# A change to a kernel

A Trainium2 kernel in raw Bass. Each change is traced through the code before it is run; then its result is given, and at the end why.

## The inputs

The reference program's inputs, by name, type and shape:

~~~text
L0_attn_x: float32 [8, 1024, 256]
L0_attn_Wq: float32 [256, 256]
L0_attn_Wk: float32 [256, 256]
L0_attn_Wv: float32 [256, 256]
L0_attn_Wo: float32 [256, 256]
L0_ffn_col_emb: float32 [16, 256]
L0_ffn_gate_w1: float32 [256, 128]
L0_ffn_gate_b1: float32 [128]
L0_ffn_gate_w2: float32 [128, 16]
L0_ffn_gate_b2: float32 [16]
L0_ffn_W_cols: float32 [16, 256, 64]
L0_ffn_b_cols: float32 [16, 64]
L0_ffn_proj_w: float32 [1024, 256]
L0_ffn_proj_b: float32 [256]
L0_ffn_ln_g: float32 [256]
L0_ffn_ln_b: float32 [256]
~~~

## The kernel

This version passes the check below. Parts that the changes do not touch are left out, as marked.

~~~python
from contextlib import ExitStack
import numpy as np
import concourse.bass as bass
from concourse import mybir
FP32 = mybir.dt.float32
BF16 = mybir.dt.bfloat16
I32 = mybir.dt.int32
U32 = mybir.dt.uint32
ALU = mybir.AluOpType
ACT = mybir.ActivationFunctionType
AX = mybir.AxisListType
P = 128
BATCH, SEQ, DIM = 8, 1024, 256
HEADS = 16
HD = DIM // HEADS
TOK = BATCH * SEQ
TILES = TOK // P
COLS, NEUR, HID = 16, 64, 128
LN_EPS = 1e-5
SIGMOID_MIN = -87.0
MASKED = -3.0e38
NORM2_MIN = 1e-24
GROUP = 512
GT = GROUP // P
VA = HD + 1
QTILES = SEQ // P
UH = 4
UNITS = HEADS // UH
TERMS = ((0, 0), (0, 1), (1, 0), (0, 2), (2, 0), (1, 1))
KROWS = len(TERMS) * HD
SHIFT = KROWS
KALL = KROWS + 3
SLOTS = -(-((TOK + COLS * (P - 1)) // P) // 4) * 4
# ... lines 34 to 40 left out
def wait(eng, sem, value):
    if isinstance(value, int) and value <= 0:
        return
    eng.wait_ge(sem, value)
def settle(eng, passed):
    eng.sem_inc(passed, 1)
# ... lines 47 to 54 left out
def project(nc, d, keep):
    with ExitStack() as ctx:
        sb = lambda n, s, t=FP32: ctx.enter_context(nc.sbuf_tensor("p_" + n, s, t))
        pb = lambda n, s: ctx.enter_context(nc.psum_tensor("p_" + n, s, FP32))
        sem = lambda n: ctx.enter_context(nc.semaphore("p_" + n))
        ident = sb("ident", [P, P])
        w_qk = sb("w_qk", [P, 2, 2 * DIM])
        w_vs = sb("w_vs", [P, 2, DIM + COLS])
        w_g1 = sb("w_g1", [P, 2, HID])
        b_g1 = sb("b_g1", [P, 1])
        w_g2 = sb("w_g2", [P, COLS])
        rope_cos = sb("rope_cos", [P, 2, SEQ])
        rope_sin = sb("rope_sin", [P, 2, SEQ])
        zero_rows = sb("zero_rows", [P, DIM])
        x_in = sb("x_in", [P, 2, GT, DIM])
        xn = sb("xn", [P, 2, GT, DIM])
# ... lines 71 to 77 stand in the diff
        rot = sb("rot", [P, 2, 4, GROUP])
        ra = sb("ra", [P, 2, 4, GROUP])
        parts = sb("parts", [P, 2, 3, 4, GROUP], BF16)
        v_st = sb("v_st", [P, 2, GT, HEADS, VA])
        ps_t = pb("ps_t", [P, 2, GROUP])
        ps_g1 = pb("ps_g1", [P, GROUP])
# ... lines 84 to 96 stand in the diff
        xn_kept = [sem(f"xn_kept{i}") for i in range(2)]
        t_ready = sem("t_ready")
# ... lines 99 to 102 left out
        raw_ready = sem("raw_ready")
        v_ready = sem("v_ready")
        v_read = sem("v_read")
        v_stored = [sem(f"v_stored{i}") for i in range(2)]
# ... lines 107 to 113 stand in the diff
        rest_ready = sem("rest_ready")
        mid_ready = sem("mid_ready")
        low_ready = sem("low_ready")
# ... lines 117 to 123 stand in the diff
                g = 2 * b + slot
# ... lines 125 to 144 stand in the diff
                for i in range(3):
                    dst = d["qk_parts"][i, :, :, bass.ts(g, GROUP)].rearrange("m p t -> p m t")
                    sp.dma_start(dst, parts[:, slot, i, :, :]).then_inc(parts_out[slot], 16)
            def body(b, first, last):
                for slot in range(2):
                    g = 2 * b + slot
                    if not last:
                        wait_apart(sp, xn_ready, g + 1, passed)
                        load_x(b + 1, slot)
                    wait_apart(sp, xn_ready, g + 1, passed)
                    sp.dma_start(keep["xn"][:, bass.ts(g, GT), :], xn[:, slot, :, :]).then_inc(xn_kept[slot], 16)
                    wait_apart(sp, raw_ready, 4 * g + 4, passed)
                    wait_apart(sp, r_ready, g - 1, passed)
                    half = P // 2
                    sp.dma_start(rot[0:half, slot, :, :], raw[half:P, slot, :, :]).then_inc(rot_ready[slot], 16)
                    sp.dma_start(rot[half:P, slot, :, :], raw[0:half, slot, :, :]).then_inc(rot_ready[slot], 16)
                    wait_apart(sp, v_read, 8 * g + 8, passed)
                    sp.dma_start(d["v_aug"][bass.ts(g, GROUP), :].rearrange("(t p) c -> p t c", p=P),
# ... lines 163 to 168 stand in the diff
                sp.wait_ge(xn_kept[slot], 16 * BATCH)
# ... lines 170 to 180 stand in the diff
                wait(pool, xn_ready, g)
# ... lines 182 to 196 stand in the diff
                    nc.gpsimd.tensor_tensor(r4, r4, sin.to_broadcast([P, 2, 2, GROUP]), ALU.mult).then_inc(b_ready, 1)
            over_batches(pool, body)
        @block.vector
        def _(dve):
# ... lines 201 to 215 stand in the diff
                wait(dve, t_ready, g - 1)
                wait(dve, xn_kept[slot], 16 * b)
                for t in range(GT):
                    ins = nc.vector.tensor_scalar(xn[:, slot, t, :], x_in[:, slot, t, :], mv[:, t, 0:1],
                                                  rstd[:, t:t + 1], ALU.subtract, ALU.mult)
                ins.then_inc(xn_ready, 1)
            def rotary(b, slot):
# ... lines 223 to 228 stand in the diff
                g = 2 * b + slot
                wait(dve, high_ready, g + 1)
                nc.vector.tensor_tensor(ra[:, slot, :, :], ra[:, slot, :, :], parts[:, slot, 0, :, :],
                                        ALU.subtract).then_inc(rest_ready, 1)
            def low(b, slot):
                g = 2 * b + slot
                wait(dve, mid_ready, g + 1)
                nc.vector.tensor_tensor(parts[:, slot, 2, :, :], ra[:, slot, :, :], parts[:, slot, 1, :, :],
# ... lines 237 to 243 stand in the diff
                    before = not (first and slot == 0)
# ... lines 245 to 249 left out
                    if after:
# ... lines 251 to 268 stand in the diff
                                          ps_g2[:, 0:GT * COLS].rearrange("p (t c) -> p t c", c=COLS)).then_inc(z_read, 1)
# ... lines 270 to 272 left out
            rotary(BATCH - 1, 1)
# ... lines 274 to 276 left out
        def _(act):
            def evacuate_x(b, slot):
                g = 2 * b + slot
                wait(act, t_ready, g + 1)
                wait(act, v_ready, GT * (g - 1))
                wait(act, g1_ready, g - 1)
                nc.scalar.activation(x_t[:, slot, :, :], ps_t[:, :, :], ACT.Copy).then_inc(xt_ready, 1)
            def high(b, slot):
# ... lines 285 to 287 left out
                nc.scalar.activation(parts[:, slot, 0, :, :], ra[:, slot, :, :], ACT.Copy).then_inc(high_ready, 1)
            def mid(b, slot):
                g = 2 * b + slot
# ... lines 291 to 297 stand in the diff
                    before = not (first and slot == 0)
                    wait(act, g1_ready, g + 1)
# ... lines 300 to 305 stand in the diff
                        nc.scalar.activation(raw[:, slot, m, :], ps_qk[:, m % 2, :], ACT.Copy).then_inc(raw_ready, 1)
                    if before:
                        high(*group_before(b, slot))
                    for m in range(2, 4):
                        wait(act, qk_ready, 4 * g + m + 1)
# ... lines 311 to 316 stand in the diff
            high(BATCH - 1, 1)
            mid(BATCH - 1, 1)
        @block.tensor
        def _(pe):
            def transposes(b, slot):
# ... lines 322 to 324 left out
                for t in range(GT):
                    for k in range(2):
# ... lines 327 to 333 stand in the diff
                    g = 2 * b + slot
                    wait(pe, xt_ready, g + 1)
                    wait(pe, hid_ready, g)
                    for k in range(2):
# ... lines 338 to 343 stand in the diff
                            ins = nc.tensor.matmul(ps_qk[:, m % 2, :], w_qk[:, k, m * P:(m + 1) * P],
                                                   x_t[:, slot, k, :], start=(k == 0), stop=(k == 1))
# ... lines 346 to 351 stand in the diff
                            ins = nc.tensor.matmul(ps_v[:, t % 2, 0:DIM + COLS], x_t[:, slot, k, t * P:(t + 1) * P],
                                                   w_vs[:, k, :], start=(k == 0), stop=(k == 1))
# ... lines 354 to 359 stand in the diff
                    ins.then_inc(g2_ready, 1)
            over_batches(pe, body)
def route(nc, d, keep):
    with ExitStack() as ctx:
        sb = lambda n, s, t=FP32: ctx.enter_context(nc.sbuf_tensor("r_" + n, s, t))
        pb = lambda n, s: ctx.enter_context(nc.psum_tensor("r_" + n, s, FP32))
# ... lines 366 to 381 stand in the diff
        pick = sb("pick", TC)
        pick_bf = sb("pick_bf", TC, BF16)
        esum = sb("esum", [P, TILES])
# ... lines 385 to 388 left out
        place = sb("place", TC)
        place_f = sb("place_f", [P, TILES])
        tile_cmp = sb("tile_cmp", [P, SLOTS, COLS])
        tile_col = sb("tile_col", [P, SLOTS])
        ps_before = pb("ps_before", [P, TILES * COLS])
        ps_total = pb("ps_total", [P, TILES * COLS])
        loaded = sem("loaded")
# ... lines 396 to 403 stand in the diff
        counted = sem("counted")
        step = sem("step")
        placed = sem("placed")
# ... lines 407 to 430 stand in the diff
            nc.scalar.activation(ez[:, :, :], lg[:, :, :], ACT.Exp, scale=-1.0).then_inc(gate_exp, 1)
            act.wait_ge(shifted, 1)
# ... lines 433 to 439 stand in the diff
                for i in range(2):
                    ins = nc.tensor.matmul(ps[:, i * 512:(i + 1) * 512], weights[:, :], flat[:, i * 512:(i + 1) * 512],
                                           start=True, stop=True)
            ins.then_inc(counted, 1)
        @block.vector
        def _(dve):
            chain = [0]
            def link(ins):
                chain[0] += 1
                ins.then_inc(step, 1)
                dve.wait_ge(step, chain[0])
# ... lines 451 to 472 stand in the diff
            link(v.tensor_tensor(pick[:, :, :], lg[:, :, :], per_tok(top), ALU.is_equal))
            link(v.tensor_tensor(pick[:, :, :], pick[:, :, :], per_col(col_rank[:, :]), ALU.mult))
            link(v.reduce_max(top[:, :], pick[:, :, :], AX.X))
            link(v.tensor_tensor(pick[:, :, :], pick[:, :, :], per_tok(top), ALU.is_equal))
# ... lines 477 to 484 left out
            count, padded, base, end, zero, first = (small[:, i, :] for i in range(6))
# ... lines 486 to 500 left out
            v.tensor_copy(keep["place"][:, :], place_f[:, :]).then_inc(placed, 1)
# ... lines 502 to 505 left out
def attend(nc, d, keep):
    with ExitStack() as ctx:
        sb = lambda n, s, t=FP32: ctx.enter_context(nc.sbuf_tensor("a_" + n, s, t))
        pb = lambda n, s: ctx.enter_context(nc.psum_tensor("a_" + n, s, FP32))
        sem = lambda n: ctx.enter_context(nc.semaphore("a_" + n))
        RING = UNITS
        BANK = 512
        q_ops = sb("q_ops", [P, RING, UH, SEQ], BF16)
        k_ops = sb("k_ops", [P, RING, UH, SEQ], BF16)
# ... lines 515 to 519 left out
        ident = sb("ident", [P, P], BF16)
# ... lines 521 to 527 left out
        MAX_BANKS, EXP_BANKS = 4, 3
        ps_max = pb("ps_max", [P, MAX_BANKS * BANK])
        ps_exp = pb("ps_exp", [P, EXP_BANKS, BANK])
# ... lines 531 to 536 stand in the diff
        o_clear = sem("o_clear")
# ... lines 538 to 592 left out
        def _(sp):
# ... lines 594 to 609 left out
            def send_rows(r, slot, items, sent):
                wait_apart(sp, maxed, items, passed)
                sp.dma_start(d["max_rows"][slot], max_rows[0:3 * UH * QTILES, slot, :]).then_inc(max_sent[slot], 16)
                wait_apart(sp, max_sent[slot], 16 * sent, passed)
                src = d["max_rows"][slot].rearrange("(a h) q -> a (h q)", a=3)
                sp.dma_start(q_ops[SHIFT:KALL, r, :, :].rearrange("a h q -> a (h q)"), src).then_inc(max_in[r], 16)
            for r in range(3):
                load_ops(0, r)
            def body(b, u, first, last):
                n = UNITS * b + u
                if not (last and u >= 1):
                    wait_apart(sp, s_ready, NPIECE * n, passed)
                    wait_apart(sp, pv_done, NGROUP * n, passed)
# ... lines 623 to 629 left out
            sp.dma_start(proj_b[:, :], d["proj_b"].unsqueeze(0).to_broadcast([P, DIM])).then_inc(bias_in, 16)
            send_rows(0, 0, LEAD, 1)
            in_slots(sp, body)
            store_o(BATCH - 1, UNITS - 1)
            for i in range(2):
# ... lines 635 to 646 stand in the diff
                                    pattern=[[1, P]], channel_multiplier=-1).then_inc(set_up, 1)
            nc.gpsimd.affine_select(out=ident[:, :], in_=ident[:, :], compare_op=ALU.not_equal, fill=1.0, base=0,
                                    pattern=[[1, P]], channel_multiplier=-1).then_inc(set_up, 1)
            def split_max(n, slot, items):
                STEPS = 3
# ... lines 652 to 654 left out
                nc.gpsimd.tensor_scalar(rest, row_max[:, slot, :], -1.0, None, ALU.mult).then_inc(split_step, 1)
                wait(pool, split_step, STEPS * n + 1)
                for i in range(2):
# ... lines 658 to 661 left out
                    wait(pool, split_step, STEPS * n + i + 2)
                settle(pool, passed)
                nc.gpsimd.tensor_copy(mp[:, 2, :], rest).then_inc(split, 1)
            def scatter(t0, t1):
# ... lines 666 to 676 stand in the diff
                n = UNITS * b + u
                if slot_flags(b, u, last)[0]:
                    split_max(n + 2, u % 2, LEAD + PER_SLOT * n + PER_SLOT)
                share = TILES // (UNITS * BATCH)
                rows = keep["xn"][:, bass.ts(n, share), :]
                nc.gpsimd.tensor_tensor(rows, rows, proj_b[:, :].unsqueeze(1).to_broadcast([P, share, DIM]),
                                        ALU.add).then_inc(biased, 1)
            in_slots(pool, body)
# ... lines 685 to 691 stand in the diff
                if item == TURN:
                    if sent:
                        wait(dve, *sent)
                    nc.vector.tensor_copy(max_rows[0:3 * UH * QTILES, slot, :],
                                          ps.bitcast(BF16)[0:3 * UH * QTILES, 0:P]).then_inc(maxed, 1)
# ... lines 697 to 743 left out
        def _(pe):
# ... lines 745 to 784 left out
            def plan(items, carry):
# ... lines 786 to 821 left out
                while i < NPIECE or im < len(items) or iv < len(values):
# ... lines 823 to 844 left out
                    else:
# ... lines 846 to 848 left out
                        if values[iv][0] == 0:
# ... lines 850 to 856 stand in the diff
                unit = at // len(MTILES)
# ... lines 858 to 862 left out
            def body(b, u, first, last):
# ... lines 864 to 866 left out
                for kind, what in plan(items, not (first and u == 0)):
# ... lines 868 to 874 left out
                    else:
                        if items[what] == TURN:
                            wait(pe, split, n + 2)
                        elif what == 0:
# ... lines 879 to 884 stand in the diff
def columns(nc, d, keep):
    with ExitStack() as ctx:
        sb = lambda n, s, t=FP32: ctx.enter_context(nc.sbuf_tensor("c_" + n, s, t))
        pb = lambda n, s: ctx.enter_context(nc.psum_tensor("c_" + n, s, FP32))
        sem = lambda n: ctx.enter_context(nc.semaphore("c_" + n))
        QUAD = 4
        QUADS = SLOTS // QUAD
        ident = sb("ident", [P, P])
        sums = sb("sums", [P, HEADS * TOK // P])
        w_up = sb("w_up", [P, COLS, 2, NEUR])
        w_down = sb("w_down", [NEUR, COLS, DIM + 1])
# ... lines 896 to 902 stand in the diff
        ps_up = pb("ps_up", [P, 2, 512])
# ... lines 904 to 908 left out
        passed = sem("passed")
        xs_in = [sem(f"xs_in{i}") for i in range(2)]
# ... lines 911 to 916 stand in the diff
        y_copied = sem("y_copied")
# ... lines 918 to 922 left out
        def column_of(eng, t):
            return eng.value_load(keep["tile_col"][0:1, bass.ds(t, 1)], min_val=0, max_val=COLS - 1)
        @block.sync
        def _(sp):
# ... lines 927 to 929 left out
            sp.dma_start(ident[:, :], d["ident"]).then_inc(consts_in, 16)
            load_quad(0, 0)
            sp.dma_start(w_up[:, :, :, :], d["w_up"].rearrange("c p k n -> p c k n")).then_inc(consts_in, 16)
            sp.dma_start(w_down[:, :, :], d["w_down"].rearrange("c p n -> p c n")).then_inc(consts_in, 16)
            load_quad(0, 1)
            sp.dma_start(sums[:, :], d["heads_t"][:, HD, :].rearrange("h (c t) -> h c t", c=P // HEADS)).then_inc(sums_in, 16)
            sp.wait_ge(inverted, 1)
            sp.dma_start(d["inv_sum"].rearrange("h (c t) -> h c t", c=P // HEADS), sums[:, :]).then_inc(sums_out, 16)
            def body(p, first, last):
                for s in range(2):
                    if not last:
                        wait_apart(sp, turned, QUAD * (2 * p + s + 1), passed)
                        load_quad(p + 1, s)
                    wait_apart(sp, y_copied, QUAD * (2 * p + s + 1), passed)
# ... lines 944 to 950 left out
        def _(dve):
            dve.wait_ge(consts_in, 16 * N_CONSTS)
# ... lines 953 to 967 stand in the diff
            over_tiles(dve, body)
        @block.scalar
        def _(act):
            def copy_y(p, r):
                t = 2 * QUAD * p + r
                wait(act, y_ready, t + 1)
                wait(act, y_out[r // QUAD], 16 * p)
                nc.scalar.activation(y[:, r // QUAD, r % QUAD, :], ps_y[:, r % 2, 0:DIM], ACT.Copy).then_inc(y_copied, 1)
# ... lines 976 to 985 stand in the diff
            copy_y(QUADS // 2 - 1, 2 * QUAD - 1)
        @block.tensor
        def _(pe):
            def turn(p, r):
# ... lines 990 to 992 left out
                for k in range(2):
                    ins = nc.tensor.transpose(ps_t[:, r % 2, k * P:(k + 1) * P],
# ... lines 995 to 1005 stand in the diff
            def body(p, r, first, last):
# ... lines 1007 to 1013 stand in the diff
                    ins = nc.tensor.matmul(ps_up[0:NEUR, r % 2, 0:P],
                                           w_tile[:, r % 2, k, :], xs_t[:, r % 2, k, :], start=(k == 0), stop=(k == 1))
                ins.then_inc(up_ready, 1)
                if not (first and r == 0):
# ... lines 1018 to 1020 left out
def combine(nc, d, keep):
    with ExitStack() as ctx:
        sb = lambda n, s, t=FP32: ctx.enter_context(nc.sbuf_tensor("o_" + n, s, t))
        pb = lambda n, s: ctx.enter_context(nc.psum_tensor("o_" + n, s, FP32))
        sem = lambda n: ctx.enter_context(nc.semaphore("o_" + n))
        RING = 4
# ... lines 1027 to 1029 left out
        ident = sb("ident", [P, P])
# ... lines 1031 to 1035 left out
        ones = sb("ones", [P, P], BF16)
        neg_half = sb("neg_half", [P, GT])
# ... lines 1038 to 1044 left out
        mv = sb("mv", [P, 2, GT, 2])
        neg_mean = sb("neg_mean", [P, 2, GT])
        rstd = sb("rstd", [P, 2, GT])
        ps = pb("ps", [P, 2, GT * DIM])
        place = sb("place", [P, 2, GT], U32)
        passed = sem("passed")
        consts_in = sem("consts_in")
        placed = sem("placed")
        set_up = sem("set_up")
# ... lines 1054 to 1059 left out
        mv_done = sem("mv_done")
# ... lines 1061 to 1063 left out
        rstd_done = sem("rstd_done")
# ... lines 1065 to 1114 left out
                nc.gpsimd.tensor_copy(place[:, r % 2, :], keep["place"][:, bass.ts(g, GT)]).then_inc(placed, 1)
# ... lines 1116 to 1155 left out
        def _(dve):
# ... lines 1157 to 1190 left out
            def body(c, r, first, last):
# ... lines 1192 to 1196 left out
                for t in range(SHARE):
                    ins = nc.vector.scalar_tensor_tensor(out=cen[:, slot, t, :], in0=cen[:, slot, t, :],
# ... lines 1199 to 1209 left out
        def _(pe):
# ... lines 1211 to 1213 left out
            def body(c, r, first, last):
# ... lines 1215 to 1217 left out
                for t in range(GT):
# ... lines 1219 to 1223 left out
                    for k in range(2):
                        ins = nc.tensor.matmul(out, heads[:, r, k, toks], w_o[:, k, :], start=False, stop=(k == 1))
                ins.then_inc(ps_ready, 1)
            over_groups(pe, body)
def build(nc, d, phases=None):
# ... lines 1229 to 1237 left out
    with ExitStack() as ctx:
        sb = lambda n, s, t=FP32: ctx.enter_context(nc.sbuf_tensor(n, s, t))
        keep = {
            "xn": sb("keep_xn", [P, TILES, DIM]),
            "weight": sb("keep_weight", [P, TILES]),
            "place": sb("keep_place", [P, TILES], U32),
            "tile_col": sb("keep_tile_col", [P, SLOTS], I32),
# ... lines 1245 to 1251 stand in the diff
            route(nc, d, keep)
        if phases != 1:
            attend(nc, d, keep)
# ... lines 1255 to 1257 left out
def host_layout(x):
# ... lines 1259 to 1263 left out
    cos = np.cos(freqs)[:, rows].T.astype(f)
    sin = np.sin(freqs)[:, rows].T.astype(f) * np.where(np.arange(P) < P // 2, f(-1), f(1))[:, None]
    scale = np.array([1.0 / np.sqrt(HD), 1.0], f)[None, :, None]
    c = np.ascontiguousarray
    return {
# ... lines 1269 to 1275 stand in the diff
        "w_down": c(np.concatenate([x["L0_ffn_proj_w"].reshape(COLS, NEUR, DIM),
                                    x["L0_ffn_b_cols"].reshape(COLS, NEUR, 1)], axis=2)),
# ... lines 1278 to 1296 left out
~~~

## The check

Each version is built for the chip and then run in the instruction-level simulator with its race detector on. The run must end, and the outputs must be finite and agree with the reference within bounds. A version can fail by a data race, a semaphore race, a deadlock, NaN or inf, wrong values, a read of memory that it has not written, or a refusal by the build. The simulator fills memory that was never written with NaN and refuses most reads of bytes that still belong to an earlier tile.

## Change 1, to the kernel above

~~~diff
--- before.py
+++ after.py
@@ -71,7 +71,10 @@
         stats = sb("stats", [P, GT, 6])
         mv = sb("mv", [P, GT, 2])
         rstd = sb("rstd", [P, GT])
-        neg_half = sb("neg_half", [P, GT])
+        sq = sb("sq", [P, GT])
+        neg_half = sb("neg_half", [P, COLS])
+        ones = sb("ones", [P, P])
+        emb_sq = sb("emb_sq", [P, 2, COLS])
         x_t = sb("x_t", [P, 2, 2, GROUP])
         hid = sb("hid", [P, 2, GROUP])
         raw = sb("raw", [P, 2, 4, GROUP])
@@ -84,13 +87,14 @@
         ps_qk = pb("ps_qk", [P, 2, GROUP])
         ps_v = pb("ps_v", [P, 2, GROUP])
         ps_g2 = pb("ps_g2", [P, GROUP])
-        weights_in = sem("weights_in")
+        router_in = sem("router_in")
+        qk_in = sem("qk_in")
+        rest_in = sem("rest_in")
         x_loaded = [sem(f"x_loaded{i}") for i in range(2)]
         consts_set = sem("consts_set")
-        zeros_out = sem("zeros_out")
+        zeros_out = [sem(f"zeros_out{i}") for i in range(2)]
         stats_done = sem("stats_done")
         mv_done = sem("mv_done")
-        mv_kept = sem("mv_kept")
         var_eps = sem("var_eps")
         rstd_done = sem("rstd_done")
         xn_ready = sem("xn_ready")
@@ -107,7 +111,14 @@
         g2_ready = sem("g2_ready")
         z_read = sem("z_read")
         rot_ready = [sem(f"rot_ready{i}") for i in range(2)]
+        norm_step = sem("norm_step")
+        normed = sem("normed")
+        emb_squared = sem("emb_squared")
+        emb_ready = sem("emb_ready")
+        emb_summed = sem("emb_summed")
+        emb_normed = sem("emb_normed")
         a_ready = sem("a_ready")
+        ak_ready = sem("ak_ready")
         b_ready = sem("b_ready")
         r_ready = sem("r_ready")
         high_ready = sem("high_ready")
@@ -117,7 +128,8 @@
         passed = sem("passed")
         parts_out = [sem(f"parts_out{i}") for i in range(2)]
         block = ctx.enter_context(nc.Block())
-        N_WEIGHTS = 10
+        ROUTER_DMAS, QK_DMAS, REST_DMAS = 3, 2, 5
+        ZERO_TILES = SLOTS // (TOK // GROUP)
         @block.sync
         def _(sp):
             def load_x(b, slot):
@@ -125,20 +137,18 @@
                 src = d["x"][bass.ts(g, GROUP), :].rearrange("(t p) c -> p t c", p=P)
                 sp.dma_start(x_in[:, slot, :, :], src).then_inc(x_loaded[slot], 16)
             load_x(0, 0)
-            sp.dma_start(ident[:, :], d["ident"]).then_inc(weights_in, 16)
-            sp.dma_start(w_g1[:, :, :], d["gate_w1"].rearrange("(k p) n -> p k n", p=P)).then_inc(weights_in, 16)
-            sp.dma_start(b_g1[:, :], d["gate_b1"].unsqueeze(1)).then_inc(weights_in, 16)
-            sp.dma_start(w_qk[:, :, 0:DIM], d["wq_t"].rearrange("(k p) n -> p k n", p=P)).then_inc(weights_in, 16)
-            sp.dma_start(w_qk[:, :, DIM:2 * DIM], d["wk_t"].rearrange("(k p) n -> p k n", p=P)).then_inc(weights_in, 16)
+            sp.dma_start(ident[:, :], d["ident"]).then_inc(router_in, 16)
+            sp.dma_start(w_g1[:, :, :], d["gate_w1"].rearrange("(k p) n -> p k n", p=P)).then_inc(router_in, 16)
+            sp.dma_start(b_g1[:, :], d["gate_b1"].unsqueeze(1)).then_inc(router_in, 16)
+            sp.dma_start(w_qk[:, :, 0:DIM], d["wq_t"].rearrange("(k p) n -> p k n", p=P)).then_inc(qk_in, 16)
+            sp.dma_start(w_qk[:, :, DIM:2 * DIM], d["wk_t"].rearrange("(k p) n -> p k n", p=P)).then_inc(qk_in, 16)
             load_x(0, 1)
-            sp.dma_start(w_vs[:, :, 0:DIM], d["wv_t"].rearrange("(k p) n -> p k n", p=P)).then_inc(weights_in, 16)
-            sp.dma_start(w_vs[:, :, DIM:DIM + COLS], d["cemb_t"].rearrange("(k p) n -> p k n", p=P)).then_inc(weights_in, 16)
-            sp.dma_start(w_g2[:, :], d["gate_w2"]).then_inc(weights_in, 16)
-            sp.dma_start(rope_cos[:, :, :], d["rope_cos"]).then_inc(weights_in, 16)
-            sp.dma_start(rope_sin[:, :, :], d["rope_sin"]).then_inc(weights_in, 16)
-            sp.wait_ge(consts_set, 3)
-            sp.dma_start(d["sorted_x"].rearrange("(t p) c -> p t c", p=P),
-                         zero_rows[:, :].unsqueeze(1).to_broadcast([P, SLOTS, DIM])).then_inc(zeros_out, 16)
+            sp.dma_start(w_vs[:, :, 0:DIM], d["wv_t"].rearrange("(k p) n -> p k n", p=P)).then_inc(rest_in, 16)
+            sp.dma_start(w_vs[:, :, DIM:DIM + COLS], d["cemb_t"].rearrange("(k p) n -> p k n", p=P)).then_inc(rest_in, 16)
+            sp.dma_start(w_g2[:, :], d["gate_w2"]).then_inc(rest_in, 16)
+            sp.dma_start(rope_cos[:, :, :], d["rope_cos"]).then_inc(rest_in, 16)
+            sp.dma_start(rope_sin[:, :, :], d["rope_sin"]).then_inc(rest_in, 16)
+            sp.wait_ge(consts_set, 4)
             def store_parts(b, slot):
                 g = 2 * b + slot
                 wait_apart(sp, low_ready, g + 1, passed)
@@ -163,6 +173,8 @@
                                  v_st[:, slot, :, :, :].rearrange("p t h e -> p t (h e)")).then_inc(v_stored[slot], 16)
                     if not (first and slot == 0):
                         store_parts(*group_before(b, slot))
+                    sp.dma_start(d["sorted_x"][bass.ts(g, ZERO_TILES * P), :].rearrange("(t p) c -> p t c", p=P),
+                                 zero_rows[:, :].unsqueeze(1).to_broadcast([P, ZERO_TILES, DIM])).then_inc(zeros_out[slot], 16)
             over_batches(sp, body)
             store_parts(BATCH - 1, 1)
             for slot in range(2):
@@ -170,11 +182,12 @@
                 sp.wait_ge(rot_ready[slot], 32 * BATCH)
                 sp.wait_ge(v_stored[slot], 16 * BATCH)
                 sp.wait_ge(parts_out[slot], 48 * BATCH)
-            sp.wait_ge(zeros_out, 16)
+                sp.wait_ge(zeros_out[slot], 16 * BATCH)
         @block.gpsimd
         def _(pool):
             pool.memset(zero_rows[:, :], 0.0).then_inc(consts_set, 1)
             pool.memset(neg_half[:, :], -0.5).then_inc(consts_set, 1)
+            pool.memset(ones[:, :], 1.0).then_inc(consts_set, 1)
             pool.memset(v_st[:, :, :, :, :], 1.0).then_inc(consts_set, 1)
             def inverse_std(g):
                 wait(pool, mv_done, GT * g + GT)
@@ -182,15 +195,37 @@
                 settle(pool, passed)
                 nc.gpsimd.tensor_scalar(rstd[:, :], mv[:, :, 1], LN_EPS, None, ALU.add).then_inc(var_eps, 1)
                 wait(pool, var_eps, g + 1)
-                nc.gpsimd.tensor_tensor(rstd[:, :], rstd[:, :], neg_half[:, :], ALU.pow).then_inc(rstd_done, 1)
-            pool.wait_ge(consts_set, 3)
+                nc.gpsimd.tensor_tensor(rstd[:, :], rstd[:, :], neg_half[:, 0:GT], ALU.pow).then_inc(rstd_done, 1)
+            def inverse_norm(g):
+                STEPS = 3
+                wait(pool, rstd_done, g + 1)
+                wait(pool, normed, g)
+                nc.gpsimd.tensor_tensor(sq[:, :], rstd[:, :], rstd[:, :], ALU.mult).then_inc(norm_step, 1)
+                wait(pool, norm_step, STEPS * g + 1)
+                nc.gpsimd.tensor_tensor(sq[:, :], sq[:, :], mv[:, :, 1], ALU.mult).then_inc(norm_step, 1)
+                wait(pool, norm_step, STEPS * g + 2)
+                settle(pool, passed)
+                nc.gpsimd.tensor_scalar(sq[:, :], sq[:, :], float(DIM), NORM2_MIN, ALU.mult, ALU.max).then_inc(norm_step, 1)
+                wait(pool, norm_step, STEPS * g + 3)
+                nc.gpsimd.tensor_tensor(keep["t_norm"][:, bass.ts(g, GT)], sq[:, :], neg_half[:, 0:GT],
+                                        ALU.pow).then_inc(normed, 1)
+            pool.wait_ge(consts_set, 4)
             inverse_std(0)
-            pool.wait_ge(weights_in, 16 * N_WEIGHTS)
+            inverse_norm(0)
+            pool.wait_ge(emb_summed, 1)
+            nc.gpsimd.tensor_tensor(keep["c_norm"][:, :], keep["c_norm"][:, :], neg_half[:, :], ALU.pow).then_inc(emb_normed, 1)
+            pool.wait_ge(rest_in, 16 * REST_DMAS)
             def body(b, first, last):
                 for slot in range(2):
                     g = 2 * b + slot
                     if not (last and slot == 1):
                         inverse_std(g + 1)
+                        inverse_norm(g + 1)
+                    wait(pool, raw_ready, 4 * g + 4)
+                    wait(pool, low_ready, g - 1)
+                    cos = rope_cos[:, 1, slot * GROUP:(slot + 1) * GROUP].unsqueeze(1)
+                    nc.gpsimd.tensor_tensor(ra[:, slot, 2:4, :], raw[:, slot, 2:4, :], cos.to_broadcast([P, 2, GROUP]),
+                                            ALU.mult).then_inc(ak_ready, 1)
                     wait(pool, rot_ready[slot], 32 * b + 32)
                     sin = rope_sin[:, :, slot * GROUP:(slot + 1) * GROUP].unsqueeze(2)
                     r4 = rot[:, slot, :, :].rearrange("p (w m) t -> p w m t", w=2)
@@ -201,15 +236,13 @@
             def norm_stats(b, slot):
                 g = 2 * b + slot
                 wait(dve, x_loaded[slot], 16 * b + 16)
-                wait(dve, rstd_done, g)
+                wait(dve, normed, g)
                 for t in range(GT):
                     nc.vector.bn_stats(stats[:, t, :], x_in[:, slot, t, :]).then_inc(stats_done, 1)
                 for t in range(GT):
                     wait(dve, stats_done, GT * g + t + 1)
                     settle(dve, passed)
                     nc.vector.bn_aggr(mv[:, t, :], stats[:, t, :]).then_inc(mv_done, 1)
-                wait(dve, mv_done, GT * g + GT)
-                nc.vector.tensor_copy(keep["mv"][:, bass.ts(g, GT), :], mv[:, :, :]).then_inc(mv_kept, 1)
             def normalise(b, slot):
                 g = 2 * b + slot
                 wait(dve, rstd_done, g + 1)
@@ -223,6 +256,7 @@
                 g = 2 * b + slot
                 wait(dve, b_ready, g + 1)
                 wait(dve, a_ready, g + 1)
+                wait(dve, ak_ready, g + 1)
                 nc.vector.tensor_tensor(ra[:, slot, :, :], ra[:, slot, :, :], rot[:, slot, :, :],
                                         ALU.add).then_inc(r_ready, 1)
             def rest(b, slot):
@@ -237,7 +271,11 @@
                                         ALU.subtract).then_inc(low_ready, 1)
             norm_stats(0, 0)
             normalise(0, 0)
-            dve.wait_ge(weights_in, 16 * N_WEIGHTS)
+            dve.wait_ge(rest_in, 16 * REST_DMAS)
+            emb = w_vs[:, :, DIM:DIM + COLS]
+            nc.vector.tensor_tensor(emb_sq[:, :, :], emb, emb, ALU.mult).then_inc(emb_squared, 1)
+            dve.wait_ge(emb_ready, 1)
+            nc.vector.tensor_scalar_max(keep["c_norm"][:, :], ps_g2[:, 0:COLS], NORM2_MIN).then_inc(emb_summed, 1)
             def body(b, first, last):
                 for slot in range(2):
                     g = 2 * b + slot
@@ -251,18 +289,10 @@
                         normalise(*group_after(b, slot))
                     if before:
                         rest(*group_before(b, slot))
-                    wait(dve, v_stored[slot], 16 * b)
-                    for t in range(GT):
-                        wait(dve, v_ready, GT * g + t + 1)
-                        ps = ps_v[:, t % 2, :]
-                        nc.vector.tensor_copy(v_st[:, slot, t, :, 0:HD],
-                                              ps[:, 0:DIM].rearrange("p (h e) -> p h e", e=HD)).then_inc(v_read, 1)
-                        nc.vector.tensor_copy(keep["sim"][:, GT * g + t, :], ps[:, DIM:DIM + COLS]).then_inc(v_read, 1)
                     wait(dve, raw_ready, 4 * g + 4)
                     wait(dve, low_ready, g - 1)
-                    cos = rope_cos[:, :, slot * GROUP:(slot + 1) * GROUP].unsqueeze(2)
-                    four = lambda a: a[:, slot, :, :].rearrange("p (w m) t -> p w m t", w=2)
-                    nc.vector.tensor_tensor(four(ra), four(raw), cos.to_broadcast([P, 2, 2, GROUP]),
+                    cos = rope_cos[:, 0, slot * GROUP:(slot + 1) * GROUP].unsqueeze(1)
+                    nc.vector.tensor_tensor(ra[:, slot, 0:2, :], raw[:, slot, 0:2, :], cos.to_broadcast([P, 2, GROUP]),
                                             ALU.mult).then_inc(a_ready, 1)
                     wait(dve, g2_ready, g + 1)
                     nc.vector.tensor_copy(keep["z"][:, bass.ts(g, GT), :],
@@ -291,7 +321,8 @@
                 wait(act, rest_ready, g + 1)
                 nc.scalar.activation(parts[:, slot, 1, :, :], ra[:, slot, :, :], ACT.Copy).then_inc(mid_ready, 1)
             evacuate_x(0, 0)
-            act.wait_ge(weights_in, 16 * N_WEIGHTS)
+            act.wait_ge(router_in, 16 * ROUTER_DMAS)
+            act.wait_ge(consts_set, 4)
             def body(b, first, last):
                 for slot in range(2):
                     g = 2 * b + slot
@@ -300,6 +331,7 @@
                     wait(act, g2_ready, g - 1)
                     nc.scalar.activation(hid[:, slot, :], ps_g1[:, :], ACT.Gelu, bias=b_g1[:, 0:1]).then_inc(hid_ready, 1)
                     wait(act, a_ready, g - 1)
+                    wait(act, ak_ready, g - 1)
                     wait(act, rot_ready[slot], 32 * b)
                     for m in range(2):
                         wait(act, qk_ready, 4 * g + m + 1)
@@ -311,6 +343,14 @@
                         nc.scalar.activation(raw[:, slot, m, :], ps_qk[:, m % 2, :], ACT.Copy).then_inc(raw_ready, 1)
                     if not (last and slot == 1):
                         evacuate_x(*group_after(b, slot))
+                    wait(act, v_stored[slot], 16 * b)
+                    for t in range(GT):
+                        wait(act, v_ready, GT * g + t + 1)
+                        ps = ps_v[:, t % 2, :]
+                        nc.scalar.activation(v_st[:, slot, t, :, 0:HD],
+                                             ps[:, 0:DIM].rearrange("p (h e) -> p h e", e=HD), ACT.Copy).then_inc(v_read, 1)
+                        nc.scalar.activation(keep["sim"][:, GT * g + t, :], ps[:, DIM:DIM + COLS],
+                                             ACT.Copy).then_inc(v_read, 1)
                     if before:
                         mid(*group_before(b, slot))
             over_batches(act, body)
@@ -327,7 +367,7 @@
                         ins = nc.tensor.transpose(ps_t[:, k, t * P:(t + 1) * P],
                                                   xn[:, slot, t, k * P:(k + 1) * P], ident[:, :])
                 ins.then_inc(t_ready, 1)
-            pe.wait_ge(weights_in, 16 * N_WEIGHTS)
+            pe.wait_ge(router_in, 16 * ROUTER_DMAS)
             transposes(0, 0)
             def body(b, first, last):
                 for slot in range(2):
@@ -338,6 +378,8 @@
                         ins = nc.tensor.matmul(ps_g1[:, :], w_g1[:, k, :], x_t[:, slot, k, :],
                                                start=(k == 0), stop=(k == 1))
                     ins.then_inc(g1_ready, 1)
+                    if first and slot == 0:
+                        pe.wait_ge(qk_in, 16 * QK_DMAS)
                     for m in range(4):
                         wait(pe, raw_ready, 4 * g + m - 1)
                         for k in range(2):
@@ -346,6 +388,13 @@
                         ins.then_inc(qk_ready, 1)
                     if not (last and slot == 1):
                         transposes(*group_after(b, slot))
+                    if first and slot == 0:
+                        pe.wait_ge(rest_in, 16 * REST_DMAS)
+                        pe.wait_ge(emb_squared, 1)
+                        for k in range(2):
+                            ins = nc.tensor.matmul(ps_g2[:, 0:COLS], ones[:, :], emb_sq[:, k, :],
+                                                   start=(k == 0), stop=(k == 1))
+                        ins.then_inc(emb_ready, 1)
                     for t in range(GT):
                         wait(pe, v_read, 2 * (GT * g + t - 1))
                         for k in range(2):
@@ -354,6 +403,8 @@
                         ins.then_inc(v_ready, 1)
                     wait(pe, hid_ready, g + 1)
                     wait(pe, z_read, g)
+                    if first and slot == 0:
+                        pe.wait_ge(emb_summed, 1)
                     for t in range(GT):
                         ins = nc.tensor.matmul(ps_g2[:, t * COLS:(t + 1) * COLS], hid[:, slot, t * P:(t + 1) * P],
                                                w_g2[:, :], start=True, stop=True)
@@ -366,16 +417,11 @@
         sem = lambda n: ctx.enter_context(nc.semaphore("r_" + n))
         TC = [P, TILES, COLS]
         CT = [P, COLS, TILES]
-        cemb = sb("cemb", [P, COLS, DIM])
         b_g2 = sb("b_g2", [P, COLS])
         col_rank = sb("col_rank", [P, COLS])
         tile_start = sb("tile_start", [P, SLOTS])
         before = sb("before", [P, P], BF16)
         ones = sb("ones", [P, P], BF16)
-        half_neg = sb("half_neg", [P, TILES])
-        c_norm = sb("c_norm", [P, COLS])
-        t_norm = sb("t_norm", [P, TILES])
-        rstd = sb("rstd", [P, TILES])
         lg = sb("lg", TC)
         ez = sb("ez", TC)
         top = sb("top", [P, TILES])
@@ -396,8 +442,6 @@
         set_up = sem("set_up")
         bias_in = sem("bias_in")
         gate_exp = sem("gate_exp")
-        norm_sq = sem("norm_sq")
-        norms = sem("norms")
         shifted = sem("shifted")
         soft_exp = sem("soft_exp")
         picked = sem("picked")
@@ -407,24 +451,16 @@
         block = ctx.enter_context(nc.Block())
         @block.sync
         def _(sp):
-            sp.dma_start(cemb[:, :, :], d["col_emb"].unsqueeze(0).to_broadcast([P, COLS, DIM])).then_inc(loaded, 16)
             sp.dma_start(b_g2[:, :], d["gate_b2"].unsqueeze(0).to_broadcast([P, COLS])).then_inc(loaded, 16)
             sp.dma_start(col_rank[:, :], d["col_rank"].unsqueeze(0).to_broadcast([P, COLS])).then_inc(loaded, 16)
             sp.dma_start(tile_start[:, :], d["tile_start"].unsqueeze(0).to_broadcast([P, SLOTS])).then_inc(loaded, 16)
         @block.gpsimd
         def _(pool):
             pool.memset(ones[:, :], 1.0).then_inc(set_up, 1)
-            pool.memset(half_neg[:, :], -0.5).then_inc(set_up, 1)
             pool.memset(before[:, :], 1.0).then_inc(set_up, 1)
-            pool.wait_ge(set_up, 3)
+            pool.wait_ge(set_up, 2)
             nc.gpsimd.affine_select(out=before[:, :], in_=before[:, :], compare_op=ALU.is_gt, fill=0.0, base=0,
                                     pattern=[[1, P]], channel_multiplier=-1).then_inc(set_up, 1)
-            nc.gpsimd.tensor_scalar(rstd[:, :], keep["mv"][:, :, 1], LN_EPS, None, ALU.add).then_inc(norms, 1)
-            pool.wait_ge(norms, 1)
-            nc.gpsimd.tensor_tensor(rstd[:, :], rstd[:, :], half_neg[:, :], ALU.pow).then_inc(norms, 1)
-            pool.wait_ge(norm_sq, 1)
-            nc.gpsimd.tensor_tensor(t_norm[:, :], t_norm[:, :], half_neg[:, :], ALU.pow).then_inc(norms, 1)
-            nc.gpsimd.tensor_tensor(c_norm[:, :], c_norm[:, :], half_neg[:, 0:COLS], ALU.pow).then_inc(norms, 1)
         @block.scalar
         def _(act):
             act.wait_ge(bias_in, 1)
@@ -433,7 +469,7 @@
             nc.scalar.activation(ez[:, :, :], place[:, :, :], ACT.Exp).then_inc(soft_exp, 1)
         @block.tensor
         def _(pe):
-            pe.wait_ge(set_up, 4)
+            pe.wait_ge(set_up, 3)
             pe.wait_ge(picked, 1)
             flat = pick_bf[:, :, :].rearrange("p t c -> p (t c)")
             for weights, ps in ((before, ps_before), (ones, ps_total)):
@@ -451,22 +487,14 @@
             v = nc.vector
             per_tok = lambda a: a[:, :].unsqueeze(2).to_broadcast(TC)
             per_col = lambda a: a.unsqueeze(1).to_broadcast(TC)
-            dve.wait_ge(loaded, 16 * 4)
+            dve.wait_ge(loaded, 16 * 3)
             link(v.tensor_tensor(lg[:, :, :], keep["z"][:, :, :], per_col(b_g2[:, :]), ALU.add))
             v.tensor_scalar_max(lg[:, :, :], lg[:, :, :], SIGMOID_MIN).then_inc(bias_in, 1)
-            link(v.tensor_tensor(cemb[:, :, :], cemb[:, :, :], cemb[:, :, :], ALU.mult))
-            link(v.reduce_sum(c_norm[:, :], cemb[:, :, :], AX.X))
-            link(v.tensor_scalar_max(c_norm[:, :], c_norm[:, :], NORM2_MIN))
-            dve.wait_ge(norms, 2)
-            link(v.tensor_tensor(t_norm[:, :], rstd[:, :], rstd[:, :], ALU.mult))
-            link(v.tensor_tensor(t_norm[:, :], t_norm[:, :], keep["mv"][:, :, 1], ALU.mult))
-            v.tensor_scalar(t_norm[:, :], t_norm[:, :], float(DIM), NORM2_MIN, ALU.mult, ALU.max).then_inc(norm_sq, 1)
             dve.wait_ge(gate_exp, 1)
             link(v.tensor_scalar_add(ez[:, :, :], ez[:, :, :], 1.0))
             link(v.reciprocal(lg[:, :, :], ez[:, :, :]))
-            dve.wait_ge(norms, 4)
-            link(v.tensor_tensor(place[:, :, :], keep["sim"][:, :, :], per_tok(t_norm), ALU.mult))
-            link(v.tensor_tensor(place[:, :, :], place[:, :, :], per_col(c_norm[:, :]), ALU.mult))
+            link(v.tensor_tensor(place[:, :, :], keep["sim"][:, :, :], per_tok(keep["t_norm"]), ALU.mult))
+            link(v.tensor_tensor(place[:, :, :], place[:, :, :], per_col(keep["c_norm"][:, :]), ALU.mult))
             link(v.tensor_tensor(lg[:, :, :], lg[:, :, :], place[:, :, :], ALU.add))
             link(v.reduce_max(top[:, :], lg[:, :, :], AX.X))
             v.tensor_tensor(place[:, :, :], lg[:, :, :], per_tok(top), ALU.subtract).then_inc(shifted, 1)
@@ -531,6 +559,7 @@
         ps_o = pb("ps_o", [P, BANK])
         passed = sem("passed")
         set_up = sem("set_up")
+        ones_set = sem("ones_set")
         scattered = sem("scattered")
         bias_in = sem("bias_in")
         biased = sem("biased")
@@ -635,12 +664,10 @@
                 sp.wait_ge(o_stored[i], 16 * UH * UNITS * BATCH // 2)
         @block.gpsimd
         def _(pool):
-            pool.memset(k_ops[SHIFT:KALL, :, :, :], 1.0).then_inc(set_up, 1)
-            pool.wait_ge(set_up, 1)
             pool.memset(future_t[:, :], 0.0).then_inc(set_up, 1)
             pool.memset(future[:, :], 0.0).then_inc(set_up, 1)
             pool.memset(ident[:, :], 0.0).then_inc(set_up, 1)
-            pool.wait_ge(set_up, 4)
+            pool.wait_ge(set_up, 3)
             nc.gpsimd.affine_select(out=future[:, SEQ - P:SEQ], in_=future[:, SEQ - P:SEQ], compare_op=ALU.is_ge,
                                     fill=MASKED, base=0, pattern=[[-1, P]], channel_multiplier=1).then_inc(set_up, 1)
             nc.gpsimd.affine_select(out=future_t[:, :], in_=future_t[:, :], compare_op=ALU.is_ge, fill=MASKED, base=0,
@@ -666,11 +693,12 @@
                 for t in range(t0, t1):
                     pool.indirect_dma_start(d["sorted_x"], bass.IndirectOffsetOnAxis(ap=keep["place"][:, t:t + 1], axis=0),
                                             keep["xn"][:, t, :], None).then_inc(scattered, 16)
-            scatter(0, 20)
+            scatter(0, 10)
+            pool.memset(k_ops[SHIFT:KALL, :, :, :], 1.0).then_inc(ones_set, 1)
             split_max(0, 0, len(MTILES))
-            scatter(20, 40)
+            scatter(10, 30)
             split_max(1, 1, 2 * len(MTILES))
-            scatter(40, TILES)
+            scatter(30, TILES)
             pool.wait_ge(scattered, 16 * TILES)
             pool.wait_ge(bias_in, 16)
             def body(b, u, first, last):
@@ -685,7 +713,7 @@
         @block.vector
         def _(dve):
             nc.vector.memset(ps_o[:, :], 0.0).then_inc(o_clear, 1)
-            dve.wait_ge(set_up, 7)
+            dve.wait_ge(set_up, 6)
             def max_item(at, ring, item, slot, sent=None):
                 wait(dve, scored, at + 1)
                 ps = max_banks(item)
@@ -850,7 +878,7 @@
                             val_end[values[iv][1]] = now
                         iv += 1
                 return order
-            pe.wait_ge(set_up, 7)
+            pe.wait_ge(set_up, 6)
             pe.wait_ge(o_clear, 1)
             for at in range(LEAD):
                 item = TURN if at == LEAD - 1 else MTILES[at % len(MTILES)]
@@ -879,6 +907,7 @@
                             wait(pe, ops_in[(u + 2) % RING], 16 * OPS_DMAS * (b + 1 + (u + 2) // UNITS))
                         back = (back_first if first else back_later)[u, what] if with_tiles else 1
                         max_item(LEAD + PER_SLOT * n + what, back, items[what], (u + 2) % RING, (u + 1) % 2)
+            pe.wait_ge(ones_set, 1)
             in_slots(pe, body)
             for gi in range(NGROUP - CARRY, NGROUP):
                 value_group(UNITS * BATCH - 1, UNITS - 1, gi)
@@ -896,7 +925,7 @@
         xs = sb("xs", [P, 2, QUAD, DIM])
         xs_t = sb("xs_t", [P, 2, 2, P])
         w_tile = sb("w_tile", [P, 2, 2, NEUR])
-        bias = sb("bias", [NEUR, 2])
+        w_out = sb("w_out", [NEUR, 2, DIM + 1])
         act_t = sb("act_t", [NEUR, 2, P])
         y = sb("y", [P, 2, QUAD, DIM])
         ps_t = pb("ps_t", [P, 2, 512])
@@ -911,6 +940,7 @@
         turned = sem("turned")
         xt_ready = sem("xt_ready")
         chosen = sem("chosen")
+        out_chosen = sem("out_chosen")
         up_ready = sem("up_ready")
         act_ready = sem("act_ready")
         y_ready = sem("y_ready")
@@ -953,15 +983,15 @@
             def body(p, r, first, last):
                 t = 2 * QUAD * p + r
                 col = column_of(dve, t)
-                wait(dve, act_ready, t - 1)
+                wait(dve, up_ready, t - 1)
                 nc.vector.tensor_copy(w_tile[:, r % 2, :, :], w_up[:, bass.ds(col, 1), :, :].rearrange(
                     "p a k n -> p (a k) n")).then_inc(chosen, 1)
-                nc.vector.tensor_copy(bias[:, r % 2:r % 2 + 1], w_down[:, bass.ds(col, 1), DIM:DIM + 1].rearrange(
-                    "p a n -> p (a n)")).then_inc(chosen, 1)
                 wait(dve, turned, t + 1)
-                wait(dve, up_ready, t - 1)
                 nc.vector.tensor_copy(xs_t[:, r % 2, :, :].rearrange("p k t -> p (k t)"),
                                       ps_t[:, r % 2, 0:2 * P]).then_inc(xt_ready, 1)
+                wait(dve, y_ready, t - 1)
+                nc.vector.tensor_copy(w_out[:, r % 2, :], w_down[:, bass.ds(col, 1), :].rearrange(
+                    "p a n -> p (a n)")).then_inc(out_chosen, 1)
                 if first and r == QUAD:
                     dve.wait_ge(sums_in, 16)
                     nc.vector.reciprocal(sums[:, :], sums[:, :]).then_inc(inverted, 1)
@@ -976,10 +1006,10 @@
             def body(p, r, first, last):
                 t = 2 * QUAD * p + r
                 wait(act, up_ready, t + 1)
-                wait(act, chosen, 2 * t + 2)
+                wait(act, out_chosen, t + 1)
                 wait(act, y_ready, t - 1)
                 nc.scalar.activation(act_t[:, r % 2, :], ps_up[0:NEUR, r % 2, 0:P], ACT.Gelu,
-                                     bias=bias[:, r % 2:r % 2 + 1]).then_inc(act_ready, 1)
+                                     bias=w_out[:, r % 2, DIM:DIM + 1]).then_inc(act_ready, 1)
                 if not (first and r == 0):
                     copy_y(*((p, r - 1) if r else (p - 1, 2 * QUAD - 1)))
             over_tiles(act, body)
@@ -995,11 +1025,10 @@
                                               xs[:, r // QUAD, r % QUAD, k * P:(k + 1) * P], ident[:, :])
                 ins.then_inc(turned, 1)
             def down(t, r):
-                col = column_of(pe, t)
                 wait(pe, act_ready, t + 1)
                 wait(pe, y_copied, t - 1)
                 nc.tensor.matmul(ps_y[:, r % 2, 0:DIM], act_t[:, r % 2, :],
-                                 w_down[:, bass.ds(col, 1), 0:DIM].rearrange("p a n -> p (a n)"),
+                                 w_out[:, r % 2, 0:DIM],
                                  start=True, stop=True).then_inc(y_ready, 1)
             pe.wait_ge(consts_in, 16 * N_CONSTS)
             turn(0, 0)
@@ -1007,7 +1036,7 @@
                 t = 2 * QUAD * p + r
                 if not (last and r == 2 * QUAD - 1):
                     turn(p + (r + 1) // (2 * QUAD), (r + 1) % (2 * QUAD))
-                wait(pe, chosen, 2 * t + 2)
+                wait(pe, chosen, t + 1)
                 wait(pe, xt_ready, t + 1)
                 wait(pe, act_ready, t - 1)
                 for k in range(2):
@@ -1245,7 +1274,8 @@
         }
         with ExitStack() as early:
             sb2 = lambda n, s: early.enter_context(nc.sbuf_tensor(n, s, FP32))
-            keep["mv"] = sb2("keep_mv", [P, TILES, 2])
+            keep["t_norm"] = sb2("keep_t_norm", [P, TILES])
+            keep["c_norm"] = sb2("keep_c_norm", [P, COLS])
             keep["sim"] = sb2("keep_sim", [P, TILES, COLS])
             keep["z"] = sb2("keep_z", [P, TILES, COLS])
             project(nc, d, keep)
@@ -1269,7 +1299,7 @@
         "x": c(x["L0_attn_x"].reshape(TOK, DIM)),
         "wq_t": c(x["L0_attn_Wq"][order].T), "wk_t": c(x["L0_attn_Wk"][order].T),
         "wv_t": c(x["L0_attn_Wv"].T), "wo_t": c(x["L0_attn_Wo"].T),
-        "col_emb": c(x["L0_ffn_col_emb"]), "cemb_t": c(x["L0_ffn_col_emb"].T),
+        "cemb_t": c(x["L0_ffn_col_emb"].T),
         "gate_w1": c(x["L0_ffn_gate_w1"]), "gate_b1": c(x["L0_ffn_gate_b1"]),
         "gate_w2": c(x["L0_ffn_gate_w2"]), "gate_b2": c(x["L0_ffn_gate_b2"]),
         "w_up": c(x["L0_ffn_W_cols"].reshape(COLS, 2, P, NEUR).transpose(0, 2, 1, 3)),
~~~

### Trace

1. Hunks in order.
- Project buffers: `sq`, wider `neg_half` [P, COLS], `ones` [P, P], `emb_sq`.
- Project semaphores: `weights_in` becomes `router_in`/`qk_in`/`rest_in`; `zeros_out` becomes a pair; `mv_kept` goes; `normed`, `norm_step`, `emb_*` and `ak_ready` arrive.
- SP: weight DMAs split 3/2/5; `consts_set` target 4; the zero fill of `sorted_x` split by group.
- Pool: memset of `ones`, `inverse_norm`, `c_norm` power, K half of the cosine product into `ra[:, slot, 2:4]`.
- DVE: `norm_stats` waits on `normed`; `emb_sq` and the PSUM read into `keep["c_norm"]` before the loop; V evacuation leaves; cosine keeps `0:2`.
- ACT: V evacuation arrives, with `ak_ready` and `consts_set` waits.
- PE: split weight waits, a ones-matmul into `ps_g2[:, 0:COLS]`, a wait on `emb_summed`.
- Route: norm work removed; `set_up` 4 to 3; `loaded` 4 to 3 DMAs.
- Attend: `k_ops` ones get `ones_set`; `set_up` 7 to 6; scatter split 10/30.
- Columns: `w_out` replaces `bias`, with `out_chosen`.
- Build/host: `keep["mv"]` becomes `t_norm`/`c_norm`; `col_emb` dropped.

2. Does project still fit per partition? SLOTS is 80. Weights through `w_g2`: 512+4096+2176+1024+4+64 = 7876. Rope 16384 gives 24260; `zero_rows` 1024 gives 25284; `x_in` and `xn` 16384 give 41668. `stats`, `mv`, `rstd`, `sq`, `neg_half`, `ones`, `emb_sq`: 96+32+16+16+64+512+128 = 864, giving 42532. `x_t` 8192 and `hid` 4096 give 54820. `raw`, `rot`, `ra` 49152 give 103972. `parts` 24576 and `v_st` 8704 give 137252. Keep: 65536+256+256+320+256+64+4096+4096 = 74880, giving 212132. The Trainium skill's SBUF page puts usable space near 208 KiB, about 212,800 bytes. About 700 bytes remain, which covers rounding of the few small tensors.

3. Do the split counts match? `router_in` receives `ident`, `w_g1`, `b_g1`: 48. `qk_in` receives 32. `rest_in` receives `w_vs` twice, `w_g2`, both ropes: 80. All waits ask for full totals. `consts_set` has four pool memsets and every wait is for 4. Counts agree.

4. Is the `inverse_norm` chain ordered? For g = 0 it waits `rstd_done` 1, then steps 1, 2, 3, then writes `keep["t_norm"]` and raises `normed` to 1. `norm_stats` for group 1 overwrites `mv` only after `normed` 1, so the read of `mv[:, :, 1]` is protected. For g = 15 the steps reach 48. `inverse_std(g + 1)` follows on the same engine, and its rewrite of `rstd` waits for `mv_done`, which depends on `normed`. Ordered.

5. Does the startup chain among DVE, pool and PE terminate? Each stream is followed in its own order.
DVE: `norm_stats(0, 0)`, `normalise(0, 0)` (so `xn_ready` = 1), `dve.wait_ge(rest_in, 80)`, `emb_sq` with `emb_squared` = 1, then `dve.wait_ge(emb_ready, 1)`. Only after that come `emb_summed` and the loop body. The body holds `normalise(*group_after(b, slot))`, the call that would raise `xn_ready` to 2. The calls before the loop cover group 0 alone.
PE: `router_in`, `transposes(0, 0)` on `xn_ready` 1, then body g = 0: gate matmuls after `xt_ready` 1, `qk_in`, four q/k matmuls.

6. Can those q/k matmuls finish? For m = 2 and 3 they need `raw_ready` 1 and 2. ACT has `xt_ready` 1 from `evacuate_x(0, 0)`, then `g1_ready` 1, Gelu, and the raw copies; at g = 0 its `a_ready` and `ak_ready` targets are negative. All four finish.

7. What is next on PE? The order in the diff is:
`if not (last and slot == 1): transposes(*group_after(b, slot))`
and only afterwards `if first and slot == 0: pe.wait_ge(rest_in, ...)`, `pe.wait_ge(emb_squared, 1)`, the ones-matmul and `ins.then_inc(emb_ready, 1)`.
So at g = 0 PE runs `transposes(0, 1)` before it can raise `emb_ready`. That call reads `xn[:, 1, t, ...]`, written by `normalise(0, 1)`. Its opening lines, 322 to 324, are left out. In the printed code `normalise` signals completion only through `xn_ready`, and an ordered read of group 1 needs the value 2.

8. Could anything else raise `xn_ready` to 2? The sole `then_inc(xn_ready, 1)` sits at the end of `normalise`, on DVE. DVE is stopped at `dve.wait_ge(emb_ready, 1)`. The sole increment of `emb_ready` is on the PE ones-matmul, behind `transposes(0, 1)`. The cycle is closed: PE needs `xn_ready` 2, DVE needs `emb_ready` 1. Pool joins, parked at `pool.wait_ge(emb_summed, 1)`; even without it, `inverse_std(1)` would need `mv_done` 8 from DVE's body. Engine queues run in program order on DVE, and the Trainium skill's TensorE page allows only weight loads to be pulled ahead, with matmuls kept in program order, so no reordering breaks the cycle.

9. Remaining places. `ps_g2` reuse is guarded by `emb_summed` before the gate matmuls. V evacuation on ACT gives `v_read` 8 per group, matching SP's `8 * g + 8`. The K cosine product has both sides guarded: `ak_ready` gates DVE's `rotary` and ACT's rewrite of `raw`.
Attend: six `set_up` increments are consistent with the wait for 6, and `ones_set` stands before `in_slots` on PE; the lead matmul operands are in left-out lines.
Columns: the rewrite of `w_out` waits `y_ready` t − 1, which follows ACT's bias read through `act_ready`. `down` reaches `w_out` through `act_ready`, itself behind `out_chosen`.

10. Weighing: the startup cycle of steps 5 to 8 does not depend on timing. It is reached in the first group of project, before route, attend or columns. Without the unseen wait the alternative would be an unordered read of `xn`, but the starting version passes and that read needs an order. The forecast is that the run stops with DVE on `emb_ready` and PE in front of the second group's transposes.

Verdict before the run: it deadlocks (chance of passing: 3 in 100).

### Result

The version deadlocked.

~~~text
DeadlockException: Deadlock detected!
simulate(): machine quiescent with 19 timeline(s) still parked — deadlock:
  core 0 I-1114: parked on SemWait { wait: SyncWait { sync_type: semaphore, id: 112, ant_name: Some("p_xn_ready"), wait_mode: sem_ge_imm, wait_value: Some(2), wait_reg: None }, receive_overhead_ns: 12 }
  core 0 I-308: parked on SemWait { wait: SyncWait { sync_type: semaphore, id: 133, ant_name: Some("p_emb_summed"), wait_mode: sem_ge_imm, wait_value: Some(1), wait_reg: None }, receive_overhead_ns: 35 }
  core 0 I-502: parked on SemWait { wait: SyncWait { sync_type: semaphore, id: 132, ant_name: Some("p_emb_ready"), wait_mode: sem_ge_imm, wait_value: Some(1), wait_reg: None }, receive_overhead_ns: 7 }
  core 0 I-73: parked on SemWait { wait: SyncWait { sync_type: semaphore, id: 122, ant_name: Some("p_v_read"), wait_mode: sem_ge_imm, wait_value: Some(8), wait_reg: None }, receive_overhead_ns: 0 }
  core 0 I-792: parked on SemWait { wait: SyncWait { sync_type: semaphore, id: 115, ant_name: Some("p_t_ready"), wait_mode: sem_ge_imm, wait_value: Some(2), wait_reg: None }, receive_overhead_ns: 8 }
[cut]
~~~

## Trying a fix

Steps 5 to 8 found this cycle: I-1114 waits for `p_xn_ready` 2, I-502 for `p_emb_ready` 1, I-308 for `p_emb_summed` 1. The ones-matmul must precede `transposes(*group_after(b, slot))`. The message is cut after five waits.

~~~diff
--- before.py
+++ after.py
@@ -387,6 +387,4 @@
                                                    x_t[:, slot, k, :], start=(k == 0), stop=(k == 1))
                         ins.then_inc(qk_ready, 1)
-                    if not (last and slot == 1):
-                        transposes(*group_after(b, slot))
                     if first and slot == 0:
                         pe.wait_ge(rest_in, 16 * REST_DMAS)
@@ -396,4 +394,6 @@
                                                    start=(k == 0), stop=(k == 1))
                         ins.then_inc(emb_ready, 1)
+                    if not (last and slot == 1):
+                        transposes(*group_after(b, slot))
                     for t in range(GT):
                         wait(pe, v_read, 2 * (GT * g + t - 1))
~~~

The ones-matmul then needs only `rest_in` 80 and `emb_squared` 1, both reachable before group 1. It releases DVE and, through `emb_summed`, pool, so `xn_ready` can reach 2. No count or buffer changes, and `ps_g2` stays guarded. The remaining risk is a second fault hidden so far: the new V evacuation on ACT, the lead matmuls before `ones_set`, or `w_out`. Their printed waits look consistent, so a pass is likely. Chance of passing: 84 in 100.

The patched version failed with a data race.

~~~text
RaceCondition: Serialization hazard (Pool instruction with Q7 core 6 writing SBUF partitions 96-111 then Pool instruction with Q7 core 0 writing SBUF partitions 96-111): the earlier instruction is Pool instruction #147 and engine Pool is only synchronized with Pool instructions through #144 when the current instruction issues; two Q7 cores both reading, or both writing, the same 16 SBUF partitions at the same time can corrupt data and hang the Pool engine (seen on trn2 hardware). Make the Pool engine wait for the earlier instruction's completion before it issues the current one.
Earlier instruction:
I-2119 :  PL TensorScalarAffineSelect out=[dt.bfloat16@a_ident_set:[[128, 128], [1, 128]]] in=[R[Pool_val_1065353216_2120], dt.bfloat16@a_ident_set:[[128, 128], [1, 128]]] base=0 pattern=[[1, 128]] channel_multiplier=-1 compare_op=AluOpType.not_equal fill_value=nan  update:S[a_set_up]++1
[cut]
~~~

### A second try, on top of the first

The first fault is gone: the run gets past the startup cycle and shows another that it hid. Pool instruction #147, I-2119, is the `affine_select` on `ident`. Pool is synchronized only through #144, the third memset, by `pool.wait_ge(set_up, 3)`; three selects follow. The later instruction is cut off, but core 0 on partitions 96-111 fits the `k_ops[SHIFT:KALL, ...]` memset, since SHIFT is 6 * 16 = 96. The change moved it behind the selects without a wait. Three memsets and three selects make `set_up` 6, so that wait must precede it. The same slip lies behind it: the removed `pool.wait_ge(set_up, 1)` ordered the memset before later Pool work, and `split_max` likely spans those partitions with core 6. A wait for `ones_set` 1 supplies that.

~~~diff
--- before.py
+++ after.py
@@ -695,5 +695,7 @@
                                             keep["xn"][:, t, :], None).then_inc(scattered, 16)
             scatter(0, 10)
+            pool.wait_ge(set_up, 6)
             pool.memset(k_ops[SHIFT:KALL, :, :, :], 1.0).then_inc(ones_set, 1)
+            pool.wait_ge(ones_set, 1)
             split_max(0, 0, len(MTILES))
             scatter(10, 30)
~~~

Both waits count only earlier Pool instructions, so neither can close a cycle: `set_up` reaches 6 from the three memsets and three selects, `ones_set` reaches 1 from the memset. They separate it from its Pool neighbours on both sides, while the move past `scatter(0, 10)` stays. No buffer or total changes. The remaining risk is a fault later in attend, in columns or combine, which the run may not have reached; their printed guards look sound. Chance of passing: 87 in 100.

The patched version passed the check.

The pass confirms both repairs together; the patched version was not run on a chip. It cures both faults. `pool.wait_ge(ones_set, 1)` was not tested alone and rests on a guess at left-out lines of `split_max`. The first try's "must precede" is too strong: moving `dve.wait_ge(emb_ready, 1)` behind the second group's `normalise`, and the pool's `emb_summed` wait later, also opens the cycle.

## Why change 1 failed

A wait is not met if its only increment lies behind an instruction that needs work queued after that wait; this comes from the code. Before the change, the startup waits on `weights_in` counted only DMAs, which needed nothing from the parked engines. A chip would hang too: the wait targets are fixed, and nothing outside the cycle increments those semaphores.

The second fault has its own rule. The Trainium skill's GPSIMD page says that consecutive Pool instructions are no barrier between Q7 cores. The cores are counted from the operand's start partition, so a memset that starts at partition 96 gives core 0 the partitions that core 6 serves in an operand starting at 0. Before the change the memset stood first in attend's pool block with `pool.wait_ge(set_up, 1)` behind it, so no select could overlap it.

The trace in hindsight. The forecast was right. Steps 5, 7 and 8 decided it: the two streams followed in order, then the sole increments of `xn_ready` and `emb_ready`. Step 2 recounts to 212132 bytes with about 700 left.

Step 7 rested on the left-out opening of `transposes`; the parked wait on `p_xn_ready` for 2 likely settles that doubt. Step 9 checked that six `set_up` increments match the wait for 6, but did not ask what orders the moved `k_ops` memset against the other Pool instructions. The failing version had that second fault in attend, hidden because its run stopped in project; the run after the first try showed it. Step 9 also left the lead matmul operands open. The patched version passes with `pe.wait_ge(ones_set, 1)` still behind the lead items, so they likely do not read the rows that the memset writes.

To carry over. When a change adds a one-time exchange between engines before or inside a software-pipelined loop, list each engine's instructions up to that wait and check that the producer's path to its increment needs nothing the waiting engine issues later. When it moves a Pool instruction, look on both sides for Pool instructions in which a different core also reads, or also writes, the same 16 partitions, and check that a completion wait or an explicit drain separates each from it.
